# A change to a kernel

A Trainium2 kernel in raw Bass. Each change is traced through the code before it is run; then its result is given, and at the end why.

## The inputs

From the reference program:

~~~python
kernel_name = 'mk_decoder_preln_d2_seqx_r4_b05f59'
~~~

The reference program's inputs, by name, type and shape:

~~~text
x: float32 [8, 256, 512]
ctx_2048: float32 [8, 256, 512]
L0_attn_W_qkv: float32 [512, 1536]
L0_attn_W_o: float32 [512, 512]
L0_xattn_time_decay: float32 [512]
L0_xattn_time_first: float32 [512]
L0_ffn_weight: float32 [512, 512]
L1_attn_qkv_w: float32 [1536, 512]
L1_attn_proj_w: float32 [512, 512]
L1_attn_proj_b: float32 [512]
L1_xattn_wq: float32 [512, 512]
L1_xattn_bq: float32 [512]
L1_xattn_wkv: float32 [1024, 512]
L1_xattn_bkv: float32 [1024]
L1_xattn_wp: float32 [512, 512]
L1_xattn_bp: float32 [512]
L1_ffn_gate_w: float32 [512, 8]
L1_ffn_w0: float32 [8, 512, 1024]
L1_ffn_w1: float32 [8, 512, 1024]
L1_ffn_wo: float32 [8, 1024, 512]
L1_ffn_decoder_segment_ids: int32 [4, 512]
L1_ffn_decoder_positions: int32 [4, 512]
~~~

## The kernel

This version passes the check below. Parts that the changes do not touch are left out, as marked.

~~~python
from contextlib import ExitStack
import concourse.bass as bass
from concourse import mybir
import numpy as np
F32 = mybir.dt.float32
F32R = mybir.dt.float32r
BF16 = mybir.dt.bfloat16
I32 = mybir.dt.int32
U32 = mybir.dt.uint32
ALU = mybir.AluOpType
ACT = mybir.ActivationFunctionType
AX = mybir.AxisListType
P = 128
NB, T, D = 8, 256, 512
TT = T // P
NT = NB * TT
KT_D = D // P
# ... lines 18 to 23 left out
SLOT_TILES = NT * 2 + NE - 1
# ... lines 25 to 64 left out
class Chain:
    def __init__(self, eng, sem):
        self.eng, self.sem, self.n = eng, sem, 0
    def fresh(self):
        self.eng.sem_clear(self.sem)
        self.n = 0
# ... lines 71 to 74 left out
class Attention:
    T_LAG, V_LAG = 2, 3
    def __init__(self, name, sem, items, banded=False, causal=False):
# ... lines 78 to 82 left out
        for i in range(self.units):
            before, between, after = items.get(i, ((), (), ()))
# ... lines 85 to 88 left out
        self.place, self.lead, self.ahead = {}, [], [0, 0, 0]
# ... lines 90 to 100 left out
        self.free = [sem(f"{name}_work{k}_free") for k in range(3)]
# ... lines 102 to 106 left out
        self.probs_ready = sem(f"{name}_probs_ready")
        self.pv_done = sem(f"{name}_pv_done")
        self.on_ready = sem(f"{name}_on_ready")
        self.x_done = sem(f"{name}_x_done")
        if banded:
            self.edge_ready = sem(f"{name}_edge_ready")
            self.keys_ready = sem(f"{name}_keys_ready")
            self.biased = sem(f"{name}_biased")
# ... lines 115 to 119 left out
    def keys(self, t):
        if self.banded:
            return (0 if t == 0 else P - WIN), NK1
        return 0, (P * (t + 1) if self.causal else T)
# ... lines 124 to 127 left out
    def use(self, b, kind, index):
        off, bank, pos, ahead = self.place[(kind, index)]
        if isinstance(b, int) and b - off < 0:
            return ahead
        return (b - off) * self.per[bank] + self.ahead[bank] + pos
    def by_scalar(self, kind, index):
        if kind == "k":
            return not self.banded
        return kind in ("T0", "turn", "wx") or (kind == "x" and (index == 0 or self.causal))
    def bank(self, kind, index):
        return self.place[(kind, index)][1]
    def run(self, eng, order, work, pass_on, mine=lambda kind, index: True, head=None):
        for kind, index, _, _ in self.lead:
            if mine(kind, index):
                work(kind, index, 0)
        def batch(b):
            if head is not None:
                head(b)
            for i, step in enumerate(self.plan):
                if isinstance(b, int) and not any(0 <= b + op[2] < NB for s in self.plan[i:] for op in s):
                    return
                for kind, index, off, bank in order(b, i, step):
                    d = b + off
                    if not isinstance(b, int) or 0 <= d < NB:
                        work(kind, index, d)
                    elif bank is not None:
                        pass_on(kind, index, bank, self.use(d, kind, index))
        for b in range(self.reach):
            batch(b)
        with eng.Fori(self.reach, NB - 1) as b:
            batch(b)
# ... lines 159 to 166 stand in the diff
        self.stats_ready = sem("cross_stats_ready")
        self.rstd_ready = sem("cross_rstd_ready")
        self.xn_ready = sem("cross_xn_ready")
# ... lines 170 to 172 left out
        self.probs_ready = sem("cross_probs_ready")
        self.pv_full = sem("cross_pv_full")
        self.pv_done = sem("cross_pv_done")
        self.on_ready = sem("cross_on_ready")
        self.x_done = sem("cross_x_done")
        self.biased = sem("cross_biased")
        self.q_scaled = sem("cross_q_scaled")
        self.q_high = sem("cross_q_high")
        self.q_low = sem("cross_q_low")
        self.k_high = sem("cross_k_high")
        self.k_low = sem("cross_k_low")
        self.top_high = sem("cross_top_high")
        self.top_low = sem("cross_top_low")
        self.top_rows = sem("cross_top_rows")
        self.ones_ready = sem("cross_ones_ready")
# ... lines 188 to 216 stand in the diff
        body(b, b + 1)
    body(NB - 1, None)
def over_steps(eng, step):
    pairs = (NB - 3) // 2
    with_number = lambda s: step(s, s % 2, s < NB, s + 1 < NB, 1 <= s <= NB, s >= 2)
# ... lines 222 to 224 left out
        for par in range(2):
            step(m * 2 + par, par, True, True, True, True)
    for s in range(2 * pairs + 2, NB + 2):
        with_number(s)
def decoder(nc, x_in, ctx_t, w_qkv0, w_o0, decay, first, w_ffn, w_qkv1, w_p1, b_p1, w_q, b_q, w_kv,
# ... lines 230 to 232 left out
    with ExitStack() as ctx:
# ... lines 234 to 241 left out
        X = sb("X", [P, NT, D])
        W_at = nc.sbuf_base
        W = sb("W", [P, 24576])
# ... lines 245 to 275 left out
        NEG_EXP, FIRST, BQ, BK, SWQ = 0, 4, 8, 12, 16
# ... lines 277 to 279 left out
        QT = area(scr, 2048, KT_D, T)
        V = area(scr, 5120, TT, D)
        KT = area(scr, 6144, 2, T)
# ... lines 283 to 294 left out
        QST = [parts_of(f"query_rows_{k}", W_at, 8192 + 4096 * k, NH0, T) for k in range(2)]
        KST = [parts_of(f"key_rows_{k}", scr_at, 4096 * k, NH0, T) for k in range(2)]
        cV = [[area(W, 16384 + 528 * (2 * k + n), NH0, DH0 + 1) for n in range(TT)] for k in range(2)]
        cV[1][1] = area(scr, 14080, NH0, DH0 + 1)
        QF = area(W, 17968, T)
# ... lines 300 to 306 left out
        QH, QL, KHi, KLo = (parts_of(n, scr_at, 12032 + 512 * k, 2, T)
# ... lines 308 to 365 left out
        def ln_stats(dve, ch, st, b):
            for t in range(TT):
                last = dve.bn_stats(stats[:, t, :], X[:, bass.ds(TT * b + t, 1), :].rearrange("p a d -> p (a d)"))
            ch.done(last)
            for t in range(TT):
                last = dve.bn_aggr(mv[:, t, :], stats[:, t, :])
            ch.done(last)
            ch.done(dve.tensor_scalar(veps, mv[:, :, 1], LN_EPS, None, ALU.add))
            dve.tensor_scalar(rstd.bitcast(I32), veps.bitcast(I32), -0.5, 1597463007.0, ALU.mult,
                              ALU.add).then_inc(st.stats_ready, 1)
        def ln_newton(pool, ch, st, b):
            pool.wait_ge(st.stats_ready, b + 1)
            for n in range(3):
                ch.done(pool.tensor_tensor(newton, rstd, rstd, ALU.mult))
                ch.done(pool.tensor_tensor(newton, newton, veps, ALU.mult))
                ch.done(pool.tensor_scalar(newton, newton, -0.5, 1.5, ALU.mult, ALU.add))
                last = pool.tensor_tensor(rstd, rstd, newton, ALU.mult)
                if n < 2:
                    ch.done(last)
            last.then_inc(st.rstd_ready, 1)
        def ln_apply(dve, st, b, t, xn=xn):
# ... lines 387 to 410 left out
        def dve_wkv(dve, ch, kind, n, b):
# ... lines 412 to 420 left out
            elif kind == "exponents":
                c = n
                if c == 0:
                    for t in range(TT):
                        bank = causal.bank("wx", t)
                        dve.wait_ge(causal.free[bank], causal.use(b, "wx", t) + 1)
# ... lines 427 to 433 left out
            elif kind == "limits" and n == 0:
                dve.tensor_scalar(E1B, Fb, 0.0, None, ALU.min)
                ch.done(dve.tensor_scalar(E2B, Fb, 0.0, None, ALU.max))
                dve.sem_inc(wkv["exps_in"], 1)
# ... lines 438 to 464 left out
            elif kind == "y":
                ch.done(dve.tensor_tensor(Vc, NUM, DEN, ALU.mult))
                dve.sem_inc(wkv["y_ready"], 1)
        def pool_wkv_values(pool, ch, b):
# ... lines 469 to 471 left out
            pool.sem_inc(wkv["ev_ready"], 1)
# ... lines 473 to 501 left out
        def pe_attention(pe, st, w_in, w_out):
            KH = KH0 if st.causal else KH1
            def copied(b, items, fill=None):
# ... lines 505 to 507 left out
                for bank in range(3):
                    mine = [(order, count) for k, order, count in counts if k == bank]
                    if mine:
                        count = max(mine, key=lambda x: x[0])[1]
                        if not (isinstance(count, int) and count == 0):
                            pe.wait_ge(st.free[bank], count)
            def turn_probs(b, u, k):
# ... lines 515 to 520 left out
                pe.wait_ge(st.probs_ready, b * st.units + (u + 1))
# ... lines 522 to 526 left out
            def scores(b, u):
                t, w, j, h0 = st.unit(u)
                k0, nk = st.keys(t)
                if t == 0 and h0 == 0:
                    copied(b, [("q", j)] if st.banded else [("q", j), ("k", j)])
                    if st.banded:
                        pe.wait_ge(st.keys_ready, b * KT_D + (j + 1))
                queries = QT[:, j, t * P:(t + 1) * P]
                if st.causal and t == 0:
                    last = pe.matmul(ps[:, 2 * (u % 2), :], queries, KH[:, j, 0:4, 0:P], start=True, stop=True)
                else:
                    for a in range(2):
                        h = h0 + 2 * a
                        keys = KH[:, j, h:h + 2, k0:k0 + nk]
                        o = ps[:, 2 * (u % 2) + a, 0:2 * nk]
                        last = pe.matmul(o, queries, keys, start=True, stop=not st.banded)
                        if st.banded:
                            last = pe.matmul(o, ident_b, outside[:, t, :, :].rearrange("p h k -> p (h k)"),
                                             start=False, stop=True)
                last.then_inc(st.scores_ready, 1)
            def values(b, u):
                t, w, j, h0 = st.unit(u)
                needed = [(f"T{k}", u) for k in range(len(st.blocks(t)))]
                if w == 0:
                    pe.wait_ge(st.on_ready, b * TT + (t + 1))
# ... lines 552 to 568 left out
            def turn(o, src):
                return pe_turn(pe, o, src, ident)
            def work(kind, n, b):
# ... lines 572 to 602 left out
                elif kind == "turn":
                    pe.wait_ge(st.on_ready, b * TT + (n + 2))
# ... lines 605 to 610 left out
            def pass_on(kind, n, bank, use):
                if use > 0:
                    pe.wait_ge(st.free[bank], use)
                pe.sem_inc(st.full[bank], 1)
            st.run(pe, lambda b, i, step: step, work, pass_on)
        def consumer(eng, st):
            def full(kind, n, b):
                eng.wait_ge(st.full[st.bank(kind, n)], st.use(b, kind, n) + 1)
                return ps[:, WORK + st.bank(kind, n), :]
            def pass_on(kind, n, bank, use):
                eng.wait_ge(st.full[bank], use + 1)
                eng.sem_inc(st.free[bank], 1)
            return full, pass_on
        def by_head(act, o, j):
            for r in range(4):
                g = slice(32 * r, 32 * r + 32)
                last = act.copy(KH0[g, j, r, :], o[g, 0:T])
            return last
        def act_attention(act, ch, st):
            KH = KH0 if st.causal else KH1
            full, pass_on = consumer(act, st)
            def exponentials(b, u):
# ... lines 633 to 639 left out
                last.then_inc(st.probs_ready, 1)
            def work(kind, n, b):
# ... lines 642 to 657 left out
                last.then_inc(st.free[st.bank(kind, n)], 1)
            def order(b, i, step):
                at = [op[0] for op in step].index("V")
                s = [op for op in step if op[0] == "S"]
                mine = [[op for op in part if st.by_scalar(*op[0:2])] for part in (step[:at], step[at:])]
# ... lines 663 to 666 left out
        def dve_attention(dve, ch, st):
            full, pass_on = consumer(dve, st)
            dve.sem_inc(st.on_ready, 1)
# ... lines 670 to 672 left out
            def maxima(b, u):
# ... lines 674 to 687 left out
                dve.tensor_reduce(negmax[:, u % 2, :], sp, AX.X, ALU.max, negate=True).then_inc(st.negmax_ready, 1)
            def normalise_out(b, t):
# ... lines 690 to 695 left out
                last.then_inc(st.on_ready, 1)
            def residual(b, t, o):
                xt = X[:, bass.ds(b * TT + t, 1), :].rearrange("p a d -> p (a d)")
                if not st.causal:
                    dve.wait_ge(st.biased, b * TT + (t + 1))
                ch.done(dve.tensor_tensor(xt, xt, o, ALU.add))
                dve.sem_inc(st.free[st.bank("proj", t)], 1)
                dve.sem_inc(st.x_done, 1)
            def work(kind, n, b):
# ... lines 705 to 720 left out
                scale = float(st.dh) ** -0.5
                if kind == "proj":
                    return residual(b, n, o)
                if kind == "wy":
                    xt = X[:, bass.ds(b * TT + n, 1), :].rearrange("p a d -> p (a d)")
                    ch.done(dve.tensor_tensor(xt, xt, o, ALU.add))
                    dve.sem_inc(st.free[st.bank(kind, n)], 1)
                    dve.sem_inc(wkv["x_done"], 1)
# ... lines 729 to 747 left out
                last.then_inc(st.free[st.bank(kind, n)], 1)
            PREP_AT = {(0, 5): [0], (0, 6): [1], (0, 7): [2], (1, 1): [3], (1, 2): [4], (1, 3): [5]}
            def order(b, i, step):
                mine = [op for op in step if op[0] == "S" or (op[0] == "V" and (op[1] + 1) % st.per_tile == 0)
                        or (op[3] is not None and not st.by_scalar(*op[0:2]))]
                mine = [("V", op[1] // st.per_tile, op[2], None) if op[0] == "V" else op for op in mine]
# ... lines 754 to 768 left out
                after = [op for op in mine if op in step[v + 1:]]
# ... lines 770 to 778 left out
        def pool_attention(pool, ch, st, bias_row=None):
            def add_bias(b):
                for t in range(TT):
                    pool.wait_ge(st.xn_ready, TT * b + t + 1)
                    xt = X[:, bass.ds(TT * b + t, 1), :].rearrange("p a d -> p (a d)")
                    pool.tensor_tensor(xt, xt, rowb[:, bias_row, :], ALU.add).then_inc(st.biased, 1)
            def causal_batch(b):
                ch.fresh()
                has = lambda d: not isinstance(d, int) or 0 <= d < NB
# ... lines 788 to 805 left out
            def keys_by_head(b, j, half):
                if half == 0:
                    pool.wait_ge(st.free[st.bank("k", j)], st.use(b, "k", j) + 1)
                for h in (4 * half, 4 * half + 2):
                    keys = KT[:, j % 2:j % 2 + 1, :].to_broadcast([P, 2, T])
# ... lines 811 to 817 left out
            def batch(b, nxt):
                ch.fresh()
                for u in range(st.units):
# ... lines 821 to 824 left out
                    if st.banded:
                        _, c, n = st.blocks(st.unit(u)[0])[1]
                        pool.wait_ge(st.probs_ready, b * st.units + (u + 1))
# ... lines 828 to 860 left out
        def through_fp8(dve, ch, src, tmp, top, inverse, n):
# ... lines 862 to 864 left out
            return dve.tensor_tensor(src, src, over_block(top, n), ALU.mult)
        def pe_cross(pe):
            st = cross
            taken = lambda i, kind, n: pe.wait_ge(st.free[st.bank(kind, n)], st.use(i, kind, n) + 1)
            def fill(i, kind, n):
                use = st.use(i, kind, n)
                if not (isinstance(use, int) and use == 0):
                    pe.wait_ge(st.free[st.bank(kind, n)], use)
# ... lines 873 to 875 left out
            def scores(i, par, u):
                t, j = divmod(u, KT_D)
                if t == 0:
                    pe.wait_ge(st.rows[j], i * 96 + 96)
                if u >= 2:
                    pe.wait_ge(st.scores_done, i * 8 + (u - 1))
                elif not (isinstance(i, int) and i == 0):
                    pe.wait_ge(st.probs_ready, i * 8 + (u - 1))
                for h in range(4):
                    last = pe.matmul(ps[:, 2 * (u % 2) + h // 2, (h % 2) * T:(h % 2 + 1) * T],
                                     QST[par][0:ROWS, 4 * j + h, t * P:(t + 1) * P], KST[par][0:ROWS, 4 * j + h, :],
                                     start=True, stop=True)
# ... lines 888 to 897 stand in the diff
                for h in range(4):
                    c = (4 * (j % 2) + h) * (DH0 + 1)
                    for k in range(TT):
                        last = pe.matmul(ps[:, 6 + j // 2, c:c + DH0 + 1], cPT[:, k, 4 * j + h, t * P:(t + 1) * P],
                                         cV[par][k][:, 4 * j + h, :], start=(k == 0), stop=(k == TT - 1))
                if j % 2 == 1:
                    last.then_inc(st.pv_full, 1)
            def turned_scores(i, par, n):
                j, k = divmod(n, TT)
                if n == 0:
                    pe.wait_ge(st.top_rows, i * 32 + 32)
                if n >= 2:
                    pe.wait_ge(st.probs_ready, i * 8 + (n - 1))
                for h in range(4):
                    last = pe.matmul(ps[:, 2 * (n % 2) + h // 2, (h % 2) * T:(h % 2 + 1) * T],
                                     KST[par][0:ROWS + 2, 4 * j + h, k * P:(k + 1) * P], QST[par][0:ROWS + 2, 4 * j + h, :],
                                     start=True, stop=True)
                last.then_inc(st.turned_full, 1)
            def top(i):
                pe.wait_ge(st.scores_done, i * 8 + 8)
                o = fill(i, "top", 0)
                for t in range(TT):
# ... lines 920 to 926 stand in the diff
                taken(i, "turn", t)
                o = fill(i, "proj", t)
                done(i, "proj", t, pe_project(pe, o, lambda k: OTb[:, k, :], lambda k: WpI[:, k, :]))
# ... lines 930 to 934 left out
            def scale(i):
                o = fill(i, "scale", 0)
                for t in range(TT):
                    last = pe.matmul(o[:, t * P:(t + 1) * P], step_rows[:, t, :], ident, start=True, stop=True)
                done(i, "scale", 0, last)
            def queries(i, j):
                if j == 0:
                    taken(i, "x", 0)
                    taken(i, "x", 1)
                o = fill(i, "q", j)
                done(i, "q", j, pe_project(pe, o[:, 0:T], lambda k: WqI[:, k, j * P:(j + 1) * P], lambda k: xqT[:, k, :]))
            def keys(i, j):
                if j == 0:
                    pe.wait_ge(ctx_loaded, i * 16 + 32)
                    if isinstance(i, int) and i == -1:
                        pe.wait_ge(st.weights_ready, 1)
                o = fill(i, "k", j)
                done(i, "k", j, pe_project(pe, o[:, 0:T], lambda k: Wkv[:, k, j * P:(j + 1) * P], lambda k: CT[:, k, :]))
            def context_values(i, n):
# ... lines 954 to 995 stand in the diff
            return w.rearrange("p (j d h) -> p j h d", j=KT_D, h=4)
        def act_cross(act, ch):
            st = cross
            def full(i, kind, n):
                act.wait_ge(st.full[st.bank(kind, n)], st.use(i, kind, n) + 1)
                return ps[:, WORK + st.bank(kind, n), :]
            def taken(kind, n, last):
                last.then_inc(st.free[st.bank(kind, n)], 1)
            def blocks(o):
                return o.bitcast(BF16)[:, 0:D].rearrange("p (k n) -> p k n", k=KT_D)
            def rows_out(i, j):
                if j >= 2:
                    act.wait_ge(st.rows[j - 2], i * 96 + 192)
                elif not (isinstance(i, int) and i == -1):
                    act.wait_ge(st.rows[j + 2], i * 96 + 96)
            def key_high(i, j):
                o = full(i, "k", j)
                rows_out(i, j)
                act.activation(KHi[:, j % 2, :], o[:, 0:T], ACT.Identity, bias=col[:, BK + j:BK + j + 1]
                               ).then_inc(st.k_high, 1)
            def query_high(i, j):
                act.wait_ge(st.q_scaled, i * 4 + (j + 5))
                if not (isinstance(i, int) and i == -1 and j == 0):
                    act.wait_ge(st.q_low, i * 4 + (j + 4))
                rows_out(i, j)
                bias, scale = col[:, BQ + j:BQ + j + 1], float(DH0) ** -0.5
                act.activation(QF, QF1[j % 2], ACT.Identity, bias=bias, scale=scale)
                act.activation(QH[:, j % 2, :], QF1[j % 2], ACT.Identity, bias=bias, scale=scale).then_inc(st.q_high, 1)
            def probs(i, n):
                j, k = divmod(n, TT)
                act.wait_ge(st.turned_full, i * 8 + (n + 1))
                act.activation(cPT[:, k, 4 * j:4 * j + 4, :], ps[:, 2 * (n % 2):2 * (n % 2) + 2, :].rearrange("p a (h q) -> p (a h) q", h=2),
                               ACT.Exp).then_inc(st.probs_ready, 1)
# ... lines 1029 to 1060 stand in the diff
                last = act.copy(by_channel(Wkv[:, k, 0:D]), raw[:, k, :].rearrange("p (j h d) -> p j h d", j=KT_D, h=4))
            last.then_inc(st.weights_ready, 1)
            st.over(act, step)
        def dve_cross(dve, ch):
            st = cross
            def full(i, kind, n):
                dve.wait_ge(st.full[st.bank(kind, n)], st.use(i, kind, n) + 1)
                return ps[:, WORK + st.bank(kind, n), :]
            def taken(kind, n, last):
                last.then_inc(st.free[st.bank(kind, n)], 1)
            def maxima(i, u):
                t, j = divmod(u, KT_D)
                dve.wait_ge(st.scores_full, i * 8 + (u + 1))
                dve.tensor_reduce(negtop[:, t, 4 * j:4 * j + 4],
                                  ps[:, 2 * (u % 2):2 * (u % 2) + 2, :].rearrange("p a (h k) -> p a h k", h=2),
                                  AX.X, ALU.max, negate=True).then_inc(st.scores_done, 1)
            def normalise(i, t, half):
                dve.wait_ge(st.pv_full, i * 4 - 3 + (2 * t + half))
                o = ps[:, 6 + half, 0:8 * (DH0 + 1)].rearrange("p (h d) -> p h d", h=8)
                ch.done(dve.reciprocal(crinv, o[:, :, DH0]))
                ch.done(dve.tensor_tensor(cOn[:, half * D // 2:(half + 1) * D // 2].rearrange("p (h d) -> p h d", h=8), o[:, :, 0:DH0],
                                          crinv.rearrange("p (h o) -> p h o", o=1).to_broadcast([P, 8, DH0]), ALU.mult))
                dve.sem_inc(st.pv_done, 1)
            def quantise_out(i, t):
                row = cOn.rearrange("p (o d) -> p o d", o=1)
                int8_steps(dve, ch, row, step_o[:, t:t + 1], step_s)
                in_int8(dve, ch, row, OQ.rearrange("p (o d) -> p o d", o=1), step_s, 1).then_inc(st.on_ready, 1)
            def quantise_x(b):
# ... lines 1089 to 1091 left out
                int8_steps(dve, ch, cxn, step_x, step_r)
                ch.done(in_int8(dve, ch, cxn, XQ, step_r, TT))
                for t in range(TT):
                    last = dve.tensor_scalar(step_rows[:, t, :], ones, step_x[:, t:t + 1], None, ALU.mult)
# ... lines 1096 to 1103 stand in the diff
                ch.done(dve.tensor_tensor(xt, xt, cOs, ALU.add))
                dve.sem_inc(st.x_done, 1)
            def top_low(i):
                o = ps[0:NH0, WORK + st.bank("top", 0), 0:T]
                dve.wait_ge(st.top_high, i + 1)
                ch.done(dve.tensor_tensor(TOPL[0:NH0, :], o, TOPH[0:NH0, :].bitcast(F32), ALU.subtract))
                dve.sem_inc(st.free[st.bank("top", 0)], 1)
                dve.sem_inc(st.top_low, 1)
# ... lines 1112 to 1123 stand in the diff
                dve.wait_ge(st.k_high, i * 4 + (j + 5))
                ch.done(dve.scalar_tensor_tensor(out=KLo[:, j % 2, :], in0=o, scalar=col[:, BK + j:BK + j + 1],
                                                 in1=KHi[:, j % 2, :].bitcast(F32), op0=ALU.add, op1=ALU.subtract))
                dve.sem_inc(st.free[st.bank("k", j)], 1)
                dve.sem_inc(st.k_low, 1)
            def context_values(i, par, n):
                o = full(i, "v", n)
# ... lines 1131 to 1163 stand in the diff
            ln_stats(dve, ch, st, 0)
            quantise_x(0)
            st.over(dve, step)
            ch.fresh()
        def pool_cross(pool, ch):
            st = cross
# ... lines 1170 to 1186 stand in the diff
                    last = pool.memset(cV[k][n][:, :, DH0:DH0 + 1], 1.0)
            ch.done(last)
            for k in range(2):
                ch.done(pool.memset(KST[k][ROWS:ROWS + 2, :, :].bitcast(F32), 1.0))
            pool.sem_inc(st.ones_ready, 1)
            ch.fresh()
            ln_newton(pool, ch, st, 0)
            st.over(pool, step)
        def sp_cross(sp):
            st = cross
            def by_head(tile, k):
                return tile[:, k, :].bitcast(F32)
            def rows(dst, par, r, j):
                return dst[par][32 * r:32 * r + 32, 4 * j:4 * j + 4, :].bitcast(F32)
            def step(i, par):
                if st.has(i, "top"):
                    sp.wait_ge(st.top_high, i + 1)
                    sp.dma_start(QST[par][ROWS:ROWS + 1, :, :].bitcast(F32), TOPH[0:NH0, :].bitcast(F32)).then_inc(st.top_rows, 16)
                    sp.wait_ge(st.top_low, i + 1)
                    sp.dma_start(QST[par][ROWS + 1:ROWS + 2, :, :].bitcast(F32), TOPL[0:NH0, :].bitcast(F32)).then_inc(st.top_rows, 16)
                if not st.has(i, "q"):
                    return
                for j in range(KT_D):
                    sp.wait_ge(st.q_high, i * 4 + (j + 5))
                    for r in (0, 2):
                        sp.dma_start(rows(QST, 1 - par, r, j), by_head(QH, j % 2)).then_inc(st.rows[j], 16)
                    sp.wait_ge(st.k_high, i * 4 + (j + 5))
                    for r in (0, 1):
                        sp.dma_start(rows(KST, 1 - par, r, j), by_head(KHi, j % 2)).then_inc(st.rows[j], 16)
                    sp.wait_ge(st.q_low, i * 4 + (j + 5))
                    sp.dma_start(rows(QST, 1 - par, 1, j), by_head(QL, j % 2)).then_inc(st.rows[j], 16)
                    sp.wait_ge(st.k_low, i * 4 + (j + 5))
                    sp.dma_start(rows(KST, 1 - par, 2, j), by_head(KLo, j % 2)).then_inc(st.rows[j], 16)
                if not (isinstance(i, int) and i == NB - 2):
                    sp.wait_ge(st.full[st.bank("v", 1)], st.use(i, "v", 1) + 1)
                    sp.dma_start(CT, ctx_t[:, bass.ds(i + 2, 1)].rearrange("p o k n -> p (o k) n")).then_inc(ctx_loaded, 16)
            sp.dma_start(CT, ctx_t[:, 0]).then_inc(ctx_loaded, 16)
            for h in range(4):
                for dst, src in ((BQ, b_q), (BK, b_k), (SWQ, step_w[:, 0, 0, :])):
                    sp.dma_start(col[h:P:4, dst:dst + 4], src[DH0 * h:DH0 * (h + 1), :]).then_inc(st.columns, 16)
            st.over(sp, step)
# ... lines 1228 to 1247 left out
        def dve_prep_int8(dve, ch, w, part):
# ... lines 1249 to 1256 left out
            else:
                ch.done(dve.tensor_scalar(raw, raw, -127.0, ROUND, ALU.max, ALU.add))
                dve.tensor_scalar(out, raw, ROUND, None, ALU.subtract).then_inc(prep_ready[w + 1], 1)
# ... lines 1260 to 1308 left out
        def dve_linear(dve, ch):
            def step(s, par, own, following, before, behind):
                x = lin_x[par]
                blocks = x.rearrange("p a (b c) -> p (a b) c", c=P)
                top, inverse = lin_steps[par]
                ch.fresh()
                if own:
# ... lines 1316 to 1320 left out
                    fp8_steps(dve, ch, blocks, top, inverse).then_inc(lin["steps_ready"], 1)
                if following:
                    ln_stats(dve, ch, lin_norm, s + 1)
                if behind:
                    for t in range(TT):
                        dve.wait_ge(lin["out_ready"], TT * (s - 2) + t + 1)
                        xt = X[:, bass.ds(TT * (s - 2) + t, 1), :].rearrange("p a d -> p (a d)")
                        dve.tensor_tensor(xt, xt, ps[:, t, :], ALU.add).then_inc(lin["x_done"], 1)
# ... lines 1329 to 1343 left out
        def act_linear(act):
            def step(s, par, own, following, before, behind):
                x = lin_x[par]
                top, inverse = lin_steps[par]
# ... lines 1348 to 1369 left out
        def pe_linear(pe):
            def turn(b, par, t):
# ... lines 1372 to 1431 left out
        def dve_route(dve, ch):
# ... lines 1433 to 1460 left out
            dve.wait_ge(r["logits_ready"], NB)
# ... lines 1462 to 1467 left out
            dve.tensor_tensor(gate_tmp[:, 0, :], best[:, :, 1], best[:, :, 0], ALU.subtract).then_inc(r["gate_in"], 1)
# ... lines 1469 to 1584 left out
        UPS, DOWNS, RING = 2 * KT_D, KT_M // 2, 6
        CHUNKS = UPS + DOWNS
# ... lines 1587 to 1622 left out
        def chunks(i, known):
            out = []
            for c in range(CHUNKS):
# ... lines 1626 to 1631 left out
                before = (i - 1) * CHUNKS + (UPS + c - c0)
# ... lines 1633 to 1641 left out
        def pe_experts(pe):
# ... lines 1643 to 1661 left out
            def step(i, par, known):
                for c, slot, before in chunks(i, known):
# ... lines 1664 to 1673 left out
                    pe.wait_ge(ex["chunk_low"], before + 1)
# ... lines 1675 to 1689 left out
            pe.sem_inc(ex["chunk_used"], RING)
            turn_rows(0, 0)
            over_tiles(pe, step)
        def act_experts(act):
            def high(out, o):
                return act.copy(out, o)
            def load_rows(i, par):
                act.dma_start(XS[:, par, :], rows_dram[bass.ds(i * P, P), :]).then_inc(rows_in[par], 16)
# ... lines 1698 to 1709 left out
            def store_y(i):
                act.wait_ge(ex["y_ready"], i + 2)
                act.dma_start(y_dram[bass.ds(i * P, P), :], YS).then_inc(y_out, 16)
# ... lines 1713 to 1715 left out
            def step(i, par, known):
                first, last = known and i == 0, known and i == SLOT_TILES
# ... lines 1718 to 1721 left out
                for c, slot, before in chunks(i, known):
# ... lines 1723 to 1725 left out
                    act.wait_ge(ex["chunk_used"], before + 1)
# ... lines 1727 to 1746 left out
        def dve_experts(dve):
            def rows_low(i):
                dve.wait_ge(ex["xt_high"], i + 1)
                dve.tensor_tensor(XST[:, 1, :, :], ps[:, XBANK, :].rearrange("p (k n) -> p k n", k=KT_D),
                                  XST[:, 0, :, :].bitcast(F32), ALU.subtract).then_inc(ex["xt_low"], 1)
# ... lines 1752 to 1760 left out
            def step(i, par, known):
                first, last = known and i == 0, known and i == SLOT_TILES
# ... lines 1763 to 1972 left out
~~~

## The check

Each version is built for the chip and then run in the instruction-level simulator with its race detector on. The run must end, and the outputs must be finite and agree with the reference within bounds. A version can fail by a data race, a semaphore race, a deadlock, NaN or inf, wrong values, a read of memory that it has not written, or a refusal by the build. The simulator fills memory that was never written with NaN and refuses most reads of bytes that still belong to an earlier tile. The race detector takes semaphore waits and drains, with what follows from them, as order. Queue order serves between TensorE's matmuls and transposes, except in the row-tile case below; on another engine it does not order a compute instruction's write after an earlier compute instruction's read, whatever the distance. It also counts as data races, when nothing orders them, two engines on one PSUM bank and 32-partition quadrant, reads included; two matmuls from different row tiles of one tiling mode into one bank and quadrant; and two Pool instructions in which different Q7 cores both read or both write the same 16 partitions, the cores being counted from each operand's start partition. A wait on an engine's compute instruction covers its earlier compute instructions. Most reads of SBUF or PSUM bytes last written under another tensor's name are refused, padding included.

## Change 1, to the kernel above

~~~diff
--- before.py
+++ after.py
@@ -159,8 +159,8 @@
         for b in range(NB - 1, NB + self.reach):
             batch(b)
 class Cross:
-    A = (("turn", 0), ("x", 0), ("scale", 0), ("q", 0), ("q", 1), ("q", 2), ("q", 3), ("turn", 1), ("v", 0))
-    B = (("proj", 0), ("x", 1), ("top", 0), ("k", 0), ("k", 1), ("k", 2), ("k", 3), ("proj", 1), ("v", 1))
+    A = (("x", 0), ("scale", 0), ("turn", 1), ("q", 1), ("k", 1), ("k", 2), ("k", 3), ("top", 0), ("v", 1))
+    B = (("x", 1), ("q", 0), ("k", 0), ("proj", 1), ("q", 2), ("q", 3), ("v", 0), ("turn", 0), ("proj", 0))
     def __init__(self, sem):
         self.full = [sem(f"cross_work{k}_full") for k in range(2)]
         self.free = [sem(f"cross_work{k}_free") for k in range(2)]
@@ -188,29 +188,28 @@
         self.columns = sem("cross_columns")
         self.weights_ready = sem("cross_weights_ready")
         self.rows = [sem(f"cross_rows_{j}") for j in range(KT_D)]
-    def has(self, i, kind):
+    def has(self, i, kind, n=0):
         if not isinstance(i, int):
             return True
-        if kind in ("turn", "proj"):
-            return 1 <= i <= NB
-        if kind in ("top", "S", "ST"):
-            return 0 <= i < NB
-        return -1 <= i <= NB - 2
+        first, last = {("turn", 0): (1, NB), ("proj", 0): (1, NB), ("turn", 1): (2, NB + 1), ("proj", 1): (2, NB + 1),
+                       ("values", 0): (1, NB), ("top", 0): (0, NB - 1), ("probs", 0): (0, NB - 1),
+                       ("probs", 1): (1, NB)}.get((kind, n), (-1, NB - 2))
+        return first <= i <= last
     def bank(self, kind, n):
         return 0 if (kind, n) in self.A else 1
     def use(self, i, kind, n):
         if not isinstance(i, int):
-            return i * 9 + (self.use(1, kind, n) - 9)
+            return i * 9 + (self.use(2, kind, n) - 18)
         mine = self.B if self.bank(kind, n) else self.A
-        before = sum(self.has(j, item[0]) for j in range(-1, i) for item in mine)
-        return before + sum(self.has(i, item[0]) for item in mine[:mine.index((kind, n))])
+        before = sum(self.has(j, *item) for j in range(-1, i) for item in mine)
+        return before + sum(self.has(i, *item) for item in mine[:mine.index((kind, n))])
     def over(self, eng, step):
         for i in (-1, 0, 1):
             step(i, i % 2)
         with eng.Fori(1, NB // 2 - 1) as m:
             for par in range(2):
                 step(m * 2 + par, par)
-        for i in (NB - 2, NB - 1, NB):
+        for i in range(NB - 2, NB + 2):
             step(i, i % 2)
 def over_batches(eng, body):
     with eng.Fori(0, NB - 1) as b:
@@ -888,10 +887,8 @@
                 last.then_inc(st.scores_full, 1)
             def values(i, par, u):
                 t, j = divmod(u, KT_D)
-                if u == 0:
-                    pe.wait_ge(st.probs_ready, i * 8)
-                    for n in range(TT):
-                        taken(i - 2, "v", n)
+                if t == 0:
+                    pe.wait_ge(st.probs_ready, i * 8 + (2 * j - 6))
                 first = isinstance(i, int) and i == 1
                 if u % 2 == 0 and not (first and t == 0):
                     pe.wait_ge(st.pv_done, i * 4 - 5 + u // 2)
@@ -920,7 +917,7 @@
                     last = pe.transpose(o[0:NH0, t * P:(t + 1) * P], negtop[:, t, :], ident)
                 done(i, "top", 0, last)
             def turn_out(i, t):
-                pe.wait_ge(st.on_ready, i * 2 + (t - 1))
+                pe.wait_ge(st.on_ready, i * 2 - (t + 1))
                 o = fill(i, "turn", t)
                 done(i, "turn", t, pe_turn(pe, o.bitcast(BF16), OQ, ident_b))
             def project_out(i, t):
@@ -954,42 +951,61 @@
                 o = fill(i, "v", n)
                 done(i, "v", n, pe_project(pe, o, lambda k: CT[:, k, n * P:(n + 1) * P], lambda k: Wkv[:, k, D:2 * D]))
             def step(i, par):
-                now, ahead, behind = st.has(i, "S"), st.has(i, "q"), st.has(i, "turn")
-                for u in range(8):
-                    if behind and u == 6:
-                        turn_out(i, 0)
-                    if now:
-                        scores(i, par, u)
-                    if behind:
-                        values(i, 1 - par, u)
-                        if u == 7:
-                            project_out(i, 0)
+                now, ahead, behind, late = st.has(i, "top"), st.has(i, "q"), st.has(i, "values"), st.has(i, "probs", 1)
+                before = 1 - par
+                if late:
+                    turned_scores(i - 1, before, 4)
+                if behind:
+                    values(i, before, 0)
                 if ahead:
                     turn_x(i, 0)
                     turn_x(i, 1)
                     scale(i)
+                if late:
+                    turned_scores(i - 1, before, 5)
+                if ahead:
+                    queries(i, 0)
+                if st.has(i, "turn", 1):
+                    turn_out(i, 1)
+                if late:
+                    turned_scores(i - 1, before, 6)
+                if behind:
+                    values(i, before, 1)
+                if ahead:
+                    keys(i, 0)
+                if late:
+                    turned_scores(i - 1, before, 7)
+                if ahead:
+                    queries(i, 1)
+                if st.has(i, "proj", 1):
+                    project_out(i, 1)
+                for u in range(2, 6):
+                    if now:
+                        scores(i, par, 2 * u - 4)
+                    if behind:
+                        values(i, before, u)
+                    if now:
+                        scores(i, par, 2 * u - 3)
+                    if ahead and u in (3, 4):
+                        queries(i, u - 1)
+                    if ahead and u < 5:
+                        keys(i, u - 1)
+                    if ahead and u == 5:
+                        context_values(i, 0)
                 if now:
                     top(i)
+                if behind:
+                    values(i, before, 6)
+                    turn_out(i, 0)
                 if ahead:
-                    for j in range(2):
-                        queries(i, j)
-                        keys(i, j)
-                for n in range(8):
+                    context_values(i, 1)
+                for n in range(4):
                     if now:
                         turned_scores(i, par, n)
-                    if ahead and n in (0, 2):
-                        queries(i, 2 + n // 2)
-                    if ahead and n in (1, 3):
-                        keys(i, 2 + n // 2)
-                    if behind and n == 4:
-                        turn_out(i, 1)
-                    if n == 5:
-                        if behind:
-                            project_out(i, 1)
-                        if ahead:
-                            context_values(i, 0)
-                    if ahead and n == 6:
-                        context_values(i, 1)
+                    if behind and n == 0:
+                        values(i, before, 7)
+                    if behind and n == 1:
+                        project_out(i, 0)
             pe.wait_ge(st.ones_ready, 1)
             st.over(pe, step)
         def by_channel(w):
@@ -1029,32 +1045,42 @@
             def out_turned(i, t):
                 taken("turn", t, act.copy(OTb, blocks(full(i, "turn", t))))
             def step(i, par):
-                now, ahead, behind = st.has(i, "S"), st.has(i, "q"), st.has(i, "turn")
-                if behind:
-                    out_turned(i, 0)
+                now, ahead, late = st.has(i, "top"), st.has(i, "q"), st.has(i, "probs", 1)
+                if late:
+                    probs(i - 1, 4)
                 if ahead:
                     for t in range(TT):
                         taken("x", t, act.copy(xqT[:, :, t * P:(t + 1) * P], blocks(full(i, "x", t))))
                     if not (isinstance(i, int) and i == -1):
                         act.wait_ge(st.q_scaled, i * 4 + 4)
                     taken("scale", 0, act.copy(step_cols, full(i, "scale", 0)[:, 0:T]))
+                if late:
+                    probs(i - 1, 5)
+                if st.has(i, "turn", 1):
+                    out_turned(i, 1)
+                if ahead:
+                    query_high(i, 0)
+                if late:
+                    probs(i - 1, 6)
+                if ahead:
+                    key_high(i, 0)
+                if late:
+                    probs(i - 1, 7)
+                if ahead:
+                    query_high(i, 1)
+                    key_high(i, 1)
+                    for j in (2, 3):
+                        query_high(i, j)
+                        key_high(i, j)
                 if now:
                     act.copy(TOPH[0:NH0, :], full(i, "top", 0)[0:NH0, 0:T]).then_inc(st.top_high, 1)
-                if ahead:
-                    for j in range(2):
-                        query_high(i, j)
-                        key_high(i, j)
-                for n in range(8):
-                    if now:
+                if st.has(i, "turn", 0):
+                    out_turned(i, 0)
+                if now:
+                    for n in range(4):
                         probs(i, n)
-                    if ahead and n in (0, 2):
-                        query_high(i, 2 + n // 2)
-                    if ahead and n in (1, 3):
-                        key_high(i, 2 + n // 2)
-                    if behind and n == 4:
-                        out_turned(i, 1)
+            ch.fresh()
             raw = area(W, 0, KT_D, D)
-            ch.fresh()
             act.wait_ge(s_w2, 16 * 3)
             ch.done(act.copy(raw, Wkv[:, :, 0:D]))
             for k in range(KT_D):
@@ -1096,8 +1122,8 @@
                 last.then_inc(st.xn_ready, 1)
             def residual(i, t):
                 o = full(i, "proj", t)
-                xt = X[:, bass.ds(i * TT + (t - TT), 1), :].rearrange("p a d -> p (a d)")
-                dve.wait_ge(st.biased, i * TT + (t - 1))
+                xt = X[:, bass.ds(i * TT - (t + 2), 1), :].rearrange("p a d -> p (a d)")
+                dve.wait_ge(st.biased, i * TT - (t + 1))
                 ch.done(dve.scalar_tensor_tensor(out=cOs, in0=o, scalar=step_o[:, t:t + 1], in1=rowb[:, SWP, :],
                                                  op0=ALU.mult, op1=ALU.mult))
                 dve.sem_inc(st.free[st.bank("proj", t)], 1)
@@ -1112,12 +1138,12 @@
             def query(i, j):
                 o = full(i, "q", j)
                 if j == 0:
-                    dve.wait_ge(st.free[0], st.use(i, "scale", 0) + 1)
+                    dve.wait_ge(st.free[st.bank("scale", 0)], st.use(i, "scale", 0) + 1)
                 if not (isinstance(i, int) and i == -1 and j < 2):
                     dve.wait_ge(st.q_high, i * 4 + (j + 3))
                 ch.done(dve.scalar_tensor_tensor(out=QF1[j % 2], in0=o[:, 0:T], scalar=col[:, SWQ + j:SWQ + j + 1],
                                                  in1=step_cols, op0=ALU.mult, op1=ALU.mult))
-                dve.sem_inc(st.free[0], 1)
+                dve.sem_inc(st.free[st.bank("q", j)], 1)
                 dve.sem_inc(st.q_scaled, 1)
             def key_low(i, j):
                 o = ps[:, WORK + st.bank("k", j), 0:T]
@@ -1131,33 +1157,46 @@
                 taken("v", n, dve.tensor_tensor(cV[1 - par][n][:, :, 0:DH0], o.rearrange("p (h d) -> p h d", h=NH0),
                                                 rowb[:, BV, :].rearrange("p (h d) -> p h d", h=NH0), ALU.add))
             def step(i, par):
-                now, ahead, behind = st.has(i, "S"), st.has(i, "q"), st.has(i, "turn")
-                after = not isinstance(i, int) or -2 <= i <= NB - 3
+                now, ahead, behind = st.has(i, "top"), st.has(i, "q"), st.has(i, "values")
+                after = not isinstance(i, int) or i <= NB - 3
                 ch.fresh()
+                if ahead:
+                    query(i, 0)
+                if behind:
+                    normalise(i, 0, 0)
+                if ahead:
+                    key_low(i, 0)
+                    query(i, 1)
+                if st.has(i, "proj", 1):
+                    residual(i, 1)
                 for u in range(8):
                     if now:
                         maxima(i, u)
-                    if behind and u % 2 == 1:
-                        normalise(i, u // 4, u // 2 % 2)
-                        if u % 4 == 3:
-                            quantise_out(i, u // 4)
-                if after:
-                    ln_stats(dve, ch, st, i + 2)
-                if behind:
-                    residual(i, 0)
+                    if u == 1:
+                        if ahead:
+                            key_low(i, 1)
+                        if after:
+                            ln_stats(dve, ch, st, i + 2)
+                    if u in (3, 5):
+                        if behind:
+                            normalise(i, u // 4, 1 - u // 4)
+                        if ahead:
+                            query(i, u // 2 + 1)
+                            key_low(i, u // 2 + 1)
+                        if behind and u == 3:
+                            quantise_out(i, 0)
+                if ahead:
+                    context_values(i, par, 0)
                 if now:
                     top_low(i)
                 if ahead:
-                    for j in range(KT_D):
-                        query(i, j)
-                        key_low(i, j)
+                    context_values(i, par, 1)
+                if behind:
+                    normalise(i, 1, 1)
+                    residual(i, 0)
+                    quantise_out(i, 1)
                 if after:
                     quantise_x(i + 2)
-                if behind:
-                    residual(i, 1)
-                if ahead:
-                    for n in range(TT):
-                        context_values(i, par, n)
             ch.fresh()
             dve.wait_ge(st.columns, 16 * 12)
             ch.done(dve.tensor_scalar(col[:, BQ:BQ + 4], col[:, BQ:BQ + 4], float(DH0) ** -0.5, None, ALU.mult))
@@ -1170,17 +1209,17 @@
             def step(i, par):
                 ch.fresh()
                 if st.has(i, "q"):
+                    for j in range(KT_D):
+                        pool.wait_ge(st.q_high, i * 4 + (j + 5))
+                        pool.tensor_tensor(QL[:, j % 2, :], QF, QH[:, j % 2, :].bitcast(F32), ALU.subtract
+                                           ).then_inc(st.q_low, 1)
+                    if not (isinstance(i, int) and i == NB - 2):
+                        ln_newton(pool, ch, st, i + 2)
                     for t in range(TT):
                         if t == 0:
                             pool.wait_ge(st.xn_ready, i + 2)
                         xt = X[:, bass.ds(i * TT + (TT + t), 1), :].rearrange("p a d -> p (a d)")
                         pool.tensor_tensor(xt, xt, rowb[:, BP, :], ALU.add).then_inc(st.biased, 1)
-                    if not (isinstance(i, int) and i == NB - 2):
-                        ln_newton(pool, ch, st, i + 2)
-                    for j in range(KT_D):
-                        pool.wait_ge(st.q_high, i * 4 + (j + 5))
-                        pool.tensor_tensor(QL[:, j % 2, :], QF, QH[:, j % 2, :].bitcast(F32), ALU.subtract
-                                           ).then_inc(st.q_low, 1)
             ch.fresh()
             for k in range(TT):
                 for n in range(TT):
~~~

### Trace

1. Hunks in order.
- `Cross.A` and `Cross.B`: new order and membership of the 9 uses of each work bank, so `bank()` changes for turn, q, k, v and top.
- `has`, `use`, `over`: per-(kind, n) ranges, a step 2 anchor in loops, and a new last step `NB + 1`.
- PE `values`: the waits on `probs_ready` and the removed waits on "v". `turn_out`: the `on_ready` count.
- PE `step`: `turned_scores` 4..7 move to the next step; x, scale, q, k, v, top, turn and proj are re-placed.
- ACT `step`: probs 4..7 are late, all `query_high` and `key_high` come before the `TOPH` copy, and `out_turned` moves.
- DVE `residual`: X tile and `biased` count. `query`: semaphore by bank. DVE `step`: reordered.
- Pool `step`: `q_low` first, then Newton, then the bias.
- `sp_cross` has no hunk.

2. Does PE fill each bank in the order of `A` and `B`? PE `step` issues x0, x1, scale, q0, turn1, k0, q1, proj1, k1, q2, k2, q3, k3, v0, top, turn0, v1, proj0. The bank 0 ones are x0, scale, turn1, q1, k1, k2, k3, top, v1, which is `A`. The bank 1 ones are x1, q0, k0, proj1, q2, q3, v0, turn0, proj0, which is `B`. The numbering agrees.

3. Is `use` right inside the loop? `i * 9 + (self.use(2, kind, n) - 18)` needs every item present from step 2 on. ("turn", 1) and ("proj", 1) have range (2, NB + 1), and the Fori covers steps 2 to 5. From i=2 through 5 each bank gains 9 uses a step, so the formula holds.

4. Are the `turn_out` and `residual` counts right? `quantise_out(i, 0)` is increment 2i-1 and `quantise_out(i, 1)` is 2i. `turn_out(i, 0)` waits for 2i-1. `turn_out(i, 1)` waits for 2i-2, the second one of step i-1. `residual(i, 1)` uses tile 2i-3 = 2(i-2)+1 and waits for `biased` 2i-2, which is batch i-2's second bias. `residual(i, 0)` uses tile 2i-2 with 2i-1. All four agree.

5. Can `quantise_out(i, 1)` overwrite OQ while `turn_out(i, 0)` reads it? DVE first passes `normalise(i, 1, 1)`, which waits `pv_full` at 4i. That increment is on the last matmul of `values(i, before, 7)`, issued after `turn_out(i, 0)`. Matmuls complete in program order on TensorE, so the reader is done. OTb is similar: `out_turned(i, 0)` waits for turn0's full count, and PE issues that turn after `project_out(i, 1)`.

6. Do the new `values` waits cover cPT? `probs_ready` must reach i*8 + 2j - 6. For i=1, j=0 that is 2: probs n=0 and 1 of step 0. For j=3 it is 8, all of step 0's. `pv_done` for i=1, u=4 is 1, the release of bank 6 by `normalise(1, 0, 0)`. The dropped `taken(i - 2, "v", n)` concerns cV written two steps back. DVE issues those writes before the maxima of step i-1, and PE waited on their `scores_done` count at `top(i-1)`.

7. Pool: does putting `q_low` before Newton starve anything? At step i DVE reaches `quantise_x(i + 2)`, the consumer of `rstd_ready`, only at its end. By then query 3 has run, so `q_high` is not held back by DVE. The bias of batch i+1 still waits for `xn_ready` at i+2. No cycle closes there.

8. The ACT order has a new neighbour relation: `query_high` 2 and 3 now precede `act.copy(TOPH[0:NH0, :], ...).then_inc(st.top_high, 1)`. Does SP need `top_high` before it can serve them? SP's `step`, unchanged, starts with:
`if st.has(i, "top"): sp.wait_ge(st.top_high, i + 1)`, then the DMA, then `sp.wait_ge(st.top_low, i + 1)`. Only after this does it enter `for j in range(KT_D)`, which issues the row DMAs that increment `st.rows[j]`.

9. First trip, i=-1. `has(-1, "top")` is false because its range is (0, NB-1), so SP goes to the rows directly. Per j there are 2 QH, 2 KHi, 1 QL and 1 KLo DMAs: six times 16 = 96. ACT's `rows_out(-1, 2)` waits `rows[0]` >= -96 + 192 = 96, which SP supplies. Step -1 completes, with `rows[j]` at 96 for every j. PE `scores` at i=0 also wants exactly 96, which confirms the count.

10. Second trip, i=0. `has(0, "top")` and `has(0, "q")` are both true, and `has(0, "probs", 1)` is false.
- ACT does x0, x1 and scale, then `query_high(0, 0)`, whose `rows_out(0, 0)` waits `rows[2]` >= 96: met. `key_high(0, 0)`, `query_high(0, 1)` and `key_high(0, 1)` wait for `rows[2]` or `rows[3]` >= 96: met.
- `query_high(0, 2)` calls `rows_out(0, 2)`: `act.wait_ge(st.rows[0], 0 * 96 + 192)`, so 192. `rows[0]` stands at 96.
- The remaining 96 come only from SP's step 0 row DMAs. SP stands at `sp.wait_ge(st.top_high, 1)`.
- The only increment of `top_high` is ACT's copy, which follows `query_high(0, 2)`, `key_high(0, 2)`, `query_high(0, 3)` and `key_high(0, 3)` in ACT's stream.
ACT waits for SP and SP waits for ACT.

11. Could something else break this cycle? `st.rows[j]` is incremented only by the DMAs in `sp_cross`, all on SP's stream behind the same wait. PE and DVE neither raise `rows` nor `top_high` in the printed lines. A wait on ACT holds the instructions behind it; its queue is strict FIFO. In the old text ACT copied top before `query_high(i, 0)`, so SP could go on; the move removes that. The cycle does not depend on timing.

12. What do the others do meanwhile? PE's `queries(0, 2)` may fill bank 1, and DVE's `query(0, 2)` waits for `q_high` at 5, already met. DVE then stops in `key_low(0, 2)`, waiting `k_high` at 7. PE stops at the fill for k3, since k2's bank is not freed. Everyone ends waiting on ACT.

13. Does an earlier fault exist in steps -1 or 0? QF is held by `q_low` at i*4+j+4, KHi and QH by `rows_out`, step_cols by `q_scaled`. cV[0] and cV[1] are written in different steps, before any `values`. No unordered pair was found there. Bodies left out, such as `int8_steps` and `ln_apply`, are not touched by the diff.

14. Forecast: the run should stop in step 0 of the cross phase, with ACT waiting for `rows[0]` >= 192 and SP for `top_high` >= 1. This is certain on every schedule. The bank numbering, residual and OQ changes look sound and rank below it.

Verdict before the run: it deadlocks (chance of passing: 3 in 100).

### Result

The version deadlocked.

~~~text
DeadlockException: Deadlock detected!
simulate(): machine quiescent with 55 timeline(s) still parked — deadlock:
  core 0 I-12025: parked on SemWait { wait: SyncWait { sync_type: semaphore, id: 147, ant_name: Some("cross_work0_free"), wait_mode: sem_ge_imm, wait_value: Some(12), wait_reg: None }, receive_overhead_ns: 29 }
  core 0 I-1213: parked on SemWait { wait: SyncWait { sync_type: semaphore, id: 162, ant_name: Some("cross_q_high"), wait_mode: sem_ge_imm, wait_value: Some(7), wait_reg: None }, receive_overhead_ns: 35 }
~~~

## Trying a fix

Steps 8 and 10 found it. `cross_work0_free` 12 is PE's fill for `keys(0, 3)`; `cross_q_high` 7 is Pool's `q_low` wait, j=2. Row DMAs must precede SP's `top_high` wait. Separately, `values` 6 and 7 must precede `context_values`, which refills the `cV` they read.

~~~diff
--- before.py
+++ after.py
@@ -991,4 +991,7 @@
                     if ahead and u < 5:
                         keys(i, u - 1)
+                    if behind and u == 5:
+                        values(i, before, 6)
+                        values(i, before, 7)
                     if ahead and u == 5:
                         context_values(i, 0)
@@ -996,5 +999,4 @@
                     top(i)
                 if behind:
-                    values(i, before, 6)
                     turn_out(i, 0)
                 if ahead:
@@ -1003,6 +1005,4 @@
                     if now:
                         turned_scores(i, par, n)
-                    if behind and n == 0:
-                        values(i, before, 7)
                     if behind and n == 1:
                         project_out(i, 0)
@@ -1239,12 +1239,5 @@
                 return dst[par][32 * r:32 * r + 32, 4 * j:4 * j + 4, :].bitcast(F32)
             def step(i, par):
-                if st.has(i, "top"):
-                    sp.wait_ge(st.top_high, i + 1)
-                    sp.dma_start(QST[par][ROWS:ROWS + 1, :, :].bitcast(F32), TOPH[0:NH0, :].bitcast(F32)).then_inc(st.top_rows, 16)
-                    sp.wait_ge(st.top_low, i + 1)
-                    sp.dma_start(QST[par][ROWS + 1:ROWS + 2, :, :].bitcast(F32), TOPL[0:NH0, :].bitcast(F32)).then_inc(st.top_rows, 16)
-                if not st.has(i, "q"):
-                    return
-                for j in range(KT_D):
+                for j in (range(KT_D) if st.has(i, "q") else ()):
                     sp.wait_ge(st.q_high, i * 4 + (j + 5))
                     for r in (0, 2):
@@ -1257,5 +1250,10 @@
                     sp.wait_ge(st.k_low, i * 4 + (j + 5))
                     sp.dma_start(rows(KST, 1 - par, 2, j), by_head(KLo, j % 2)).then_inc(st.rows[j], 16)
-                if not (isinstance(i, int) and i == NB - 2):
+                if st.has(i, "top"):
+                    sp.wait_ge(st.top_high, i + 1)
+                    sp.dma_start(QST[par][ROWS:ROWS + 1, :, :].bitcast(F32), TOPH[0:NH0, :].bitcast(F32)).then_inc(st.top_rows, 16)
+                    sp.wait_ge(st.top_low, i + 1)
+                    sp.dma_start(QST[par][ROWS + 1:ROWS + 2, :, :].bitcast(F32), TOPL[0:NH0, :].bitcast(F32)).then_inc(st.top_rows, 16)
+                if st.has(i, "q") and not (isinstance(i, int) and i == NB - 2):
                     sp.wait_ge(st.full[st.bank("v", 1)], st.use(i, "v", 1) + 1)
                     sp.dma_start(CT, ctx_t[:, bass.ds(i + 2, 1)].rearrange("p o k n -> p (o k) n")).then_inc(ctx_loaded, 16)
~~~

The row DMAs of a step no longer depend on that step's `top_high`, and step `NB - 1` still sends its top rows. `top_rows` is awaited only after `context_values(i, 1)`, so no new cycle appears. With `values` 6 and 7 first, the full count of "v" covers the readers of `cV`. OQ loses its `pv_full` cover, but `residual(i, 0)` still waits for `proj` 0, which follows `turn_out(i, 0)`. Left-out bodies are the remaining risk. Chance of passing: 82 in 100.

The patched version passed the check.

The pass confirms that the cycle is gone; the patched version was not run on a chip. The `cV` hunk was never tested alone. "Row DMAs must precede SP's `top_high` wait" holds only for j=0 and 1, which `rows_out(i, 2)` and `rows_out(i, 3)` await. The patch cures the fault, but holds the top-row DMAs behind j=2 and 3 as well, and gives up `values` 7 beside `turned_scores`.

## Why change 1 failed

The rule comes from the code: two in-order streams stop when each waits for an increment that lies behind the other's wait. The kernel before the change copied top before `query_high(i, 0)`, and its PE issued `top(i)` before `queries` and `keys`, so SP could go on. A chip would hang too.

The code shows a second fault, which the deadlock hid. In step i `values` reads `cV[1 - par]`, and `context_values` on DVE refills `cV[1 - par]` for a batch two later. DVE's write is ordered only behind the "v" matmul and the matmuls that PE issued before it, so every reader has to be issued first. Before the change all eight `values` preceded both `context_values` on PE. The change put `values` 6 and 7 behind `context_values(i, 0)`. No run showed this fault, since the first one stopped in step 0.

The trace in hindsight. The forecast was right. Steps 8 to 10 decided it. The message bears out step 12's parked PE; the Pool wait follows from step 10, though step 12 does not name it. The trace did not note that `top` also lies behind k3 on PE, a second path into the same cycle. Step 13 holds for steps -1 and 0, which it asks about: they write `cV[0]` and `cV[1]` before any `values` runs. The trace missed the `cV` fault because it did not carry that check on to step 1, the first step in which `values` reads the buffer that `context_values` refills. Step 5 rests on `values` 7 coming after `turn_out(i, 0)`; in the patched version `residual(i, 0)` gives that order instead.

To carry over. When work is reordered on one engine, walk every unchanged in-order stream that consumes its signals, here the DMA issuer, and check from the first full step on that no wait stands ahead of the increments which the reordered engine now needs first. Then, for each double buffer, check that all its readers are ordered before the refill, by a wait of their own or a drain, or, as here with TensorE's matmuls, by being compute instructions issued on the same engine ahead of the compute instruction whose count the writer awaits.
